# A change to a kernel

A Trainium2 kernel in raw Bass. Each change is traced through the code before it is run; then its result is given, and at the end why.

## The inputs

From the reference program:

~~~python
kernel_name = 'mk_seq_postln_d1_jaxref_r4_0c7530'
_drawn_inputs = setup_inputs
def setup_inputs(seed: int=0):
    np.random.seed(seed)
    _w = jnp.asarray
    def _L0_attn_setup():
        import jax, jax.numpy as jnp
        import numpy as np
        B, T, D = (1, 1024, 256)
        H, KD, VD = (16, 64, 64)
        MIN_THETA, MAX_THETA = (1.0, 10000.0)
        def _sin_cos(t, d, dtype):
            half = d // 2
            p = jnp.arange(half, dtype=dtype) / (half - 1)
            thetas = MIN_THETA * (MAX_THETA / MIN_THETA) ** p
            pos = jnp.arange(t, dtype=dtype)[:, None] / thetas[None, :]
            return (jnp.sin(pos), jnp.cos(pos))
        def _rope(x, sin, cos):
            d = x.shape[-1] // 2
            x_hi, x_lo = (x[..., :d], x[..., d:])
            y_lo = x_lo * cos + x_hi * sin
            y_hi = x_hi * cos - x_lo * sin
            return jnp.concatenate([y_lo, y_hi], axis=-1)
        key = jax.random.key(seed)
        k0, k1, k2 = jax.random.split(key, 3)
        x = jax.random.normal(k0, (B, T, D), dtype=jnp.float32)
        W_in = jax.random.normal(k1, ((2 * KD + VD) * H, D), dtype=jnp.float32) * 0.02
        b_in = jnp.zeros(((2 * KD + VD) * H,), dtype=jnp.float32)
        W_out = jax.random.normal(k2, (D, H * VD), dtype=jnp.float32) * 0.02
        b_out = jnp.zeros((D,), dtype=jnp.float32)
        return {'x': x, 'W_in': W_in, 'b_in': b_in, 'W_out': W_out, 'b_out': b_out}
    _L0_attn_in = _L0_attn_setup()
    def _L0_ffn_setup():
        import jax, jax.numpy as jnp
        import numpy as np
        N_EXPERTS = 16
        TOP_K = int(N_EXPERTS * 0.2)
        EPS = 1e-12
        key = jax.random.key(seed)
        ks = jax.random.split(key, 6)
        B, T, D, H, E = (4, 256, 256, 512, N_EXPERTS)
        x = jax.random.normal(ks[0], (B, T, D), dtype=jnp.float32)
        gate = jax.random.normal(ks[1], (D, E), dtype=jnp.float32)
        W1 = jax.random.normal(ks[2], (E, D, H), dtype=jnp.float32) * (1.0 / np.sqrt(D))
        b1 = jax.random.normal(ks[3], (E, H), dtype=jnp.float32) * 0.02
        W2 = jax.random.normal(ks[4], (E, H, D), dtype=jnp.float32) * (1.0 / np.sqrt(H))
        b2 = jax.random.normal(ks[5], (E, D), dtype=jnp.float32) * 0.02
        return {'x': x, 'gate': gate, 'W1': W1, 'b1': b1, 'W2': W2, 'b2': b2}
    _L0_ffn_in = _L0_ffn_setup()
    _d = {'L0_attn_x': _L0_attn_in['x'], 'L0_attn_W_in': _L0_attn_in['W_in'], 'L0_attn_b_in': _L0_attn_in['b_in'], 'L0_attn_W_out': _L0_attn_in['W_out'], 'L0_attn_b_out': _L0_attn_in['b_out'], 'L0_ffn_gate': _L0_ffn_in['gate'], 'L0_ffn_W1': _L0_ffn_in['W1'], 'L0_ffn_b1': _L0_ffn_in['b1'], 'L0_ffn_W2': _L0_ffn_in['W2'], 'L0_ffn_b2': _L0_ffn_in['b2']}
    _x0 = _d['L0_attn_x']
    _d['L0_attn_x'] = jax.random.normal(jax.random.fold_in(jax.random.key(seed), 1), (4, 1024, 256), dtype=_x0.dtype)
    del _x0
    return _d
def setup_inputs(seed=0):
    import zlib
    import numpy as np
    out = dict(_drawn_inputs(seed))
    spreads = {'L0_attn_b_in': (0.0, 0.1), 'L0_attn_b_out': (0.0, 0.1)}
    factors = {'L0_ffn_b1': 5.124, 'L0_ffn_b2': 3.541}
    for name, (base, spread) in spreads.items():
        noise = np.random.default_rng([zlib.crc32(name.encode()), seed]).standard_normal(out[name].shape)
        drawn = base * np.exp(spread * noise) if base else spread * noise
        out[name] = jnp.asarray(drawn.astype(out[name].dtype))
    for name, factor in factors.items():
        out[name] = (out[name] * factor).astype(out[name].dtype)
    return out
~~~

## The kernel

This version passes the check below. Parts that the changes do not touch are left out, as marked.

~~~python
from contextlib import ExitStack
import numpy as np
import concourse.bass as bass
from concourse import mybir
ALU = mybir.AluOpType
ACT = mybir.ActivationFunctionType
AX_X = mybir.AxisListType.X
F32 = mybir.dt.float32
F32R = mybir.dt.float32r
BF16 = mybir.dt.bfloat16
I32 = mybir.dt.int32
U32 = mybir.dt.uint32
P = 128
B, T, D = 4, 1024, 256
H, HD = 16, 64
HALF = HD // 2
NTOK = B * T
TILES = NTOK // P
TB = T // P
DK = D // P
# ... lines 21 to 69 left out
def attention_phase(nc, A, dram, shared):
# ... lines 71 to 74 left out
    with ExitStack() as ctx:
        def sb(name, shape, dt):
            return ctx.enter_context(nc.sbuf_tensor(name, shape, dt))
        def sem(name):
            return ctx.enter_context(nc.semaphore(name))
        x1 = sb("x1_now", [P, 2 * TB, D], F32)
# ... lines 81 to 83 left out
        woT = sb("woT", [P, PAIRS, D], F32)
# ... lines 85 to 134 left out
        w_raw_qk = prob[:, 0:PAIRS * 2 * D].rearrange("p (n h d) -> p n h d", n=PAIRS, h=2)
        w_raw_v = acc_flat.rearrange("p (n d) -> p n d", n=PAIRS)
        wo_raw = acc_flat.rearrange("p (r c) -> p r c", r=2)
        def x_raw(b, t):
            if b < 2:
                return x1[:, b * TB + t, :]
            if b == 2:
                return (yT, inv)[t // 4][:].rearrange("p a (i d) -> p (a i) d", d=D)[:, t % 4, :]
# ... lines 143 to 185 left out
        def _(sp):
# ... lines 187 to 195 left out
            for b in range(2):
                sp.dma_start(x1[:, b * TB:(b + 1) * TB, :], xv[b]).then_inc(x_in[b], 16)
# ... lines 198 to 208 left out
            for c, t in enumerate((yT, inv)):
                sp.dma_start(t[:].rearrange("p a (i d) -> p (a i) d", d=D),
                             xv[2][:, 4 * c:4 * c + 4, :]).then_inc(x_in[2], 16)
            sp.dma_start(v_sb[:, 0].rearrange("p t s c -> p t (s c)"), xv[3]).then_inc(x_in[3], 16)
            for t, src in ((shared["bout"], A["b_out"].rearrange("(a d) -> a d", a=1).broadcast_to([P, D])),
# ... lines 214 to 238 left out
            def part(rows, c):
                return rows[..., 512 * c:512 * c + 512]
            def put_halves(n, s, c):
# ... lines 242 to 246 left out
                for a, t in enumerate((hi, lo)):
                    sp.dma_start(part(hilo[s, a], c), part(t[:], c).bitcast(F32)).then_inc(hl_st[c], 16)
            def stack(n, s, c, second):
# ... lines 250 to 252 left out
                q_hi, k_hi, q_lo, k_lo = (part(hilo[s, a, 64 * i:64 * i + 64].rearrange("(h p) f c -> (p f) h c", h=2), c)
                                          for a in range(2) for i in range(2))
                if second:
                    for dst, src in ((q2[s][0:64, c], q_lo), (part(k2[s][0:64], c), k_hi)):
                        sp.dma_start(dst.bitcast(F32), src).then_inc(qk2_ld[c][s], 16)
                else:
                    for dst, src in ((q1[s][0:64], q_hi), (q1[s][64:P], q_hi), (k1[s][0:64], k_hi), (k1[s][64:P], k_lo)):
                        sp.dma_start(part(dst, c).bitcast(F32), src).then_inc(qk_ld[c][s], 16)
# ... lines 261 to 291 left out
            def store_x(it, b):
                sp.wait_ge(m["o_done"], 4 * it)
                sp.dma_start(row(xacc, b).rearrange("p (t d) -> p t d", d=D),
                             x1[:, b % 2 * TB:b % 2 * TB + TB, :] if isinstance(b, int) else
                             x1[:, bass.ds(b % 2 * TB, TB), :]).then_inc(m["x_st"], 16)
            def next_x(b):
                sp.wait_ge(m["x_st"], 16 * (b + 1))
                sp.dma_start(x1[:, b % 2 * TB:b % 2 * TB + TB, :], xv[b + 2]).then_inc(m["x_back"], 16)
# ... lines 300 to 323 left out
        def _(pool):
# ... lines 325 to 338 left out
            def turn(it, phase, order):
                for e, ahead in order:
# ... lines 341 to 345 left out
                    if kind == "a":
# ... lines 347 to 350 left out
                        nc.gpsimd.tensor_tensor(roped[:], rot[:, 0, :], rot[:, 1, :],
                                                ALU.subtract if half else ALU.add).then_inc(m["added"], 1)
# ... lines 353 to 364 left out
                    elif kind == "K":
# ... lines 366 to 376 left out
                        nc.gpsimd.tensor_tensor(sums, old, probs(q), ALU.add).then_inc(m["sum_p"], 1)
            turns(nc.gpsimd, turn, POOL_ORDER)
        @block.tensor
        def _(pe):
# ... lines 381 to 451 left out
            def turn(it, phase, order):
                for e, ahead in order:
# ... lines 454 to 506 left out
                    elif kind == "D":
# ... lines 508 to 523 left out
                    elif kind == "O":
                        pe.wait_ge(m["g_done"], 2 * n + q // 2 + 1)
                        for ii in range(2):
                            c0 = (2 * (q % 2) + ii) * P
                            ins = nc.tensor.matmul(t_ps[:, ii * D:(ii + 1) * D], yT[:, q // 2, c0:c0 + P],
# ... lines 529 to 533 left out
        def _(act):
            def high_halves(first, end):
                for u in range(first, end):
# ... lines 537 to 542 left out
                    nc.scalar.activation(setup_places(u)[0], src, ACT.Copy).then_inc(m["setup_hi"], 1)
            def finish_high_halves():
                high_halves(EARLY, NW + NX)
                for i, (r, c) in enumerate(WO_UNITS):
                    act.wait_ge(m["setup_tr"], NW + NX + i + 1)
                    nc.scalar.activation(woT[:, 4 * c:4 * c + 4, r * P:(r + 1) * P],
                                         setup_bank(NW + NX + i).rearrange("p (j c) -> p j c", j=4),
                                         ACT.Copy).then_inc(m["wo_ev"], 1)
# ... lines 551 to 553 left out
            def turn(it, phase, order):
                for e, ahead in order:
# ... lines 556 to 577 left out
                    elif kind == "w":
                        act.wait_ge(m["turned"], 2 * n + q + 1)
                        wait_for(act, m_ld[q], 16 * n, n - 1)
                        nc.scalar.activation(mrow[q][:], t_ps[0:8, 0:P], ACT.Copy).then_inc(m_row[q], 1)
# ... lines 582 to 584 left out
                    elif kind == "h":
# ... lines 586 to 588 left out
                        nc.scalar.activation(hi[:, q % 2, 512 * (q // 2):512 * (q // 2) + 512], roped[:],
                                             ACT.Copy).then_inc(m["hi_done"], 1)
                        if isinstance(n, int) and n == 0 and q == 1:
                            finish_high_halves()
                    elif kind == "v":
# ... lines 594 to 597 left out
                        nc.scalar.activation(v_sb[:, pairs, t:t + 2].rearrange("p t s c -> p (t s c)"), g_ps[:, q - 2, :],
                                             ACT.Copy).then_inc(m["v_taken"], 1)
                    elif kind == "N":
                        act.wait_ge(m["pv_done"], UNITS * n + (4 if q == 0 else UNITS))
                        wait_for(act, m["o_fill"], 4 * (n - 1) + 2 * q + 2, n - 1)
                        nc.scalar.activation(yT[:, q, :], y_ps[:], ACT.Copy).then_inc(m["y_taken"], 1)
                    elif kind == "d":
                        act.wait_ge(m["d_fill"], 2 * n + q + 1)
                        wait_for(act, m["g_done"], 2 * (n - 1) + q + 1, n - 1)
                        nc.scalar.activation(inv[:, q, :], t_ps[:], ACT.Copy).then_inc(m["d_taken"], 1)
            turns(nc.scalar, turn, ACT_ORDER)
        @block.vector
        def _(dve):
# ... lines 611 to 619 left out
            def v_bias():
                dve.wait_ge(m["wo_ev"], 4)
                nc.vector.tensor_scalar(vo[:], woT[:, 0, :], bias[:, 2, 0:1], None, ALU.mult).then_inc(m["vo_done"], 1)
                for p in range(1, PAIRS):
                    dve.wait_ge(m["vo_done"], p)
                    nc.vector.scalar_tensor_tensor(out=vo[:], in0=woT[:, p, :], scalar=bias[:, 2, p:p + 1], in1=vo[:],
                                                   op0=ALU.mult, op1=ALU.add).then_inc(m["vo_done"], 1)
            def turn(it, phase, order):
                for e, ahead in order:
# ... lines 629 to 643 left out
                    elif kind == "r":
# ... lines 645 to 648 left out
                        for k, (src, tab) in enumerate(((1, cos), (0, sin)) if half == 0 else ((0, cos), (1, sin))):
                            ins = nc.vector.scalar_tensor_tensor(out=rot[:, k, :], in0=g_ps[:, src, :],
                                                                 scalar=bias[:, src, bass.ds(n % PAIRS, 1)],
                                                                 in1=tab[:, cs], op0=ALU.add, op1=ALU.mult)
# ... lines 653 to 656 left out
                    elif kind == "k":
# ... lines 658 to 665 left out
                        elif q == 1:
                            ins = nc.vector.tensor_tensor(sums, probs(0)[:, :, P:512], probs(1), ALU.add)
                        else:
                            dve.wait_ge(m["sum_d"], D_SUMS * n + q)
                            ins = nc.vector.tensor_tensor(sums, sums, probs(q), ALU.add)
                        ins.then_inc(m["sum_d"], 1)
                    elif kind == "R":
                        c, i = q // 4, q % 4
                        dve.wait_ge(m["d_taken"], 2 * n + c + 1)
                        part = inv[:, c, i * P:(i + 1) * P]
                        nc.vector.reciprocal(part, part).then_inc(inv_done[c], 1)
                    elif kind == "G":
                        dve.wait_ge(inv_done[q], 4 * (n + 1))
                        dve.wait_ge(m["y_taken"], 2 * n + q + 1)
                        nc.vector.tensor_tensor(yT[:, q, :], yT[:, q, :], inv[:, q, :], ALU.mult)\
                            .then_inc(m["g_done"], 1)
                    elif kind == "o":
                        dve.wait_ge(m["o_fill"], 4 * n + q + 1)
                        wait_for(dve, m["o_done"], 4 * (n - 1) + q + 1, n - 1)
                        dve.wait_ge(m["x_back"], 16 * (n // PAIRS + 1))
                        rows = x1[:, bass.ds(n // PAIRS % 2 * TB + 2 * q, 2), :].rearrange("p t d -> p (t d)")
                        nc.vector.tensor_tensor(rows, t_ps[:], rows, ALU.add).then_inc(m["o_done"], 1)
            low_halves(0, EARLY)
            dve.wait_ge(m["tab_in"], 32)
            dve.wait_ge(m["bias_in"], 16 * 9)
            turns(nc.vector, turn, DVE_ORDER)
E_, TOPK, HID = 16, 3, 512
HK = HID // P
XIN = 4
SLOT_TILES = (NTOK * TOPK + E_ * (P - 1)) // P
SLOT_TILES += -SLOT_TILES % XIN
GRP = 4
PLACES = 4
def routing_phase(nc, A, dram, S):
    bout, gate = S["bout"], S["gate"]
    x1, w1, w2, b1T = S["x1"], S["w1"], S["w2"], S["b1T"]
    src_i, dst_i, wts, gT, etile, b2r, ident = (S[k] for k in "src_i dst_i wts gT etile b2r ident".split())
    with ExitStack() as ctx:
        def sb(name, shape, dt):
            return ctx.enter_context(nc.sbuf_tensor(name, shape, dt))
        b1row = sb("b1row", [E_, HID], F32)
        tri = sb("tri", [P, P], BF16)
        ones = sb("ones", [P, P], BF16)
        onesf = sb("onesf", [P, P], F32)
        stats = sb("stats", [P, TILES, 6], F32)
        mv = sb("mv", [P, TILES, 2], F32)
        r = [sb(f"ln_{i}", [P, TILES], F32) for i in range(5)]
        EARLY_BIASES = 10
        HOT = 8
        LG = 8
        BY_POOL = 5
        xtt = sb("xtt", [P, 2, 512], F32)
        prob = sb("gprob", [P, TILES, E_], F32)
        tmp = sb("gtmp", [P, TILES, E_], F32)
        red = sb("red", [P, 2, TILES], F32)
        top = sb("top", [P, TILES, 8], F32)
        topi = sb("topi", [P, TILES, 8], U32)
        topf = sb("topf", [P, TOPK, TILES], F32)
        io16 = sb("io16", [P, E_], F32)
        iot = sb("iot", [P, SLOT_TILES], F32)
        oh = sb("oh", [P, TOPK, TILES, E_], F32)
        hot = oh[:].rearrange("p k t e -> p (k t e)")
        hot = hot.bitcast(BF16)
        row_hot = hot[:, 0:HOT * P].rearrange("p (i c) -> p i c", i=HOT)
        row_hot_k = hot[:, HOT * P:2 * HOT * P].rearrange("p (i c) -> p i c", i=HOT)
        tile_hot = hot[:, 2 * HOT * P:HOT * (2 * P + SLOT_TILES)].rearrange("p (i c) -> p i c", i=HOT)
        mask = sb("gmask", [P, TILES, E_], F32)
        maskb = sb("gmaskb", [P, TILES, E_], BF16)
        tot = sb("tot", [P, E_, TILES], F32)
        back = tot[:].rearrange("p e t -> p (e t)")[:, 0:2 * SLOT_TILES].rearrange("p (i c) -> p i c", i=2)
        inc = sb("inc", [P, E_, TILES], F32)
        zero = sb("gzero", [P, E_ * TILES], F32)
        cnt = sb("cnt", [P, 6, E_], F32)
        cnti = sb("cnti", [P, 2, E_], I32)
        slots = sb("slots", [P, TILES, E_], F32)
        slotf = sb("slotf", [P, TOPK, TILES], F32)
        sloti = sb("sloti", [P, 3, TOPK, TILES], I32)
        row_of = sb("row_of", [P, TOPK, TILES], F32)
        tile_of = sb("tile_of", [P, TOPK, TILES], F32)
# ... lines 745 to 751 stand in the diff
        tr_ps = ctx.enter_context(nc.psum_tensor("tr_ps", [P, 2, 512], F32))
        lg_ps = ctx.enter_context(nc.psum_tensor("lg_ps", [P, 512], F32))
        b1_ps = ctx.enter_context(nc.psum_tensor("b1_ps", [P, 512], F32))
        pre_ps = ctx.enter_context(nc.psum_tensor("pre_ps", [P, 512], F32))
        all_ps = ctx.enter_context(nc.psum_tensor("all_ps", [P, 512], F32))
        lt_ps = [all_ps, pre_ps]
        lt_sb = [tmp[:].rearrange("p t e -> p (t e)"), prob[:].rearrange("p t e -> p (t e)")]
# ... lines 759 to 765 stand in the diff
        block = ctx.enter_context(nc.Block())
        @block.sync
        def _(sp):
            for b in range(B):
                sp.dma_start(x1[:, b * TB:(b + 1) * TB, :],
                             dram["xacc"][b].rearrange("p (t d) -> p t d", t=TB)).then_inc(x1_in[b], 16)
            sp.dma_start(b1row[:], A["b1"]).then_inc(m["r_small"], 16)
            sp.wait_ge(m["r_b2z"], 1)
            for i in range(4):
                sp.dma_start(b2r[32 * i:32 * i + E_, :], A["b2"]).then_inc(m["r_b2"], 16)
            for e in range(E_):
                sp.dma_start(w1[:, e], A["W1"][e].rearrange("(k p) h -> p k h", p=P)).then_inc(m["r_w"], 16)
                sp.dma_start(w2[:, e], A["W2"][e].rearrange("(k p) d -> p k d", p=P)).then_inc(m["r_w"], 16)
            xn = dram["xn"].rearrange("(t p) d -> p t d", p=P)
            for g in range(0, TILES, LG):
                sp.wait_ge(m["r_x1"], g + LG)
                sp.dma_start(xn[:, g:g + LG, :], x1[:, g:g + LG, :]).then_inc(m["r_stored"], 16)
            sp.wait_ge(m["r_stored"], 16 * TILES // LG)
            sp.wait_ge(m["r_b2"], 64)
            sp.wait_ge(m["r_w"], 32 * E_)
        @block.gpsimd
        def _(pool):
            pool.memset(b2r[:], 0.0).then_inc(m["r_b2z"], 1)
            pool.memset(tri[:], 1.0).then_inc(m["r_const"], 1)
            pool.memset(ones[:], 1.0).then_inc(m["r_const"], 1)
            pool.memset(zero[:], 0.0).then_inc(m["r_const"], 1)
            pool.iota(io16[:], pattern=[[1, E_]], base=0, channel_multiplier=0,
                      allow_small_or_imprecise_dtypes=True).then_inc(m["r_const"], 1)
            pool.iota(iot[:], pattern=[[1, SLOT_TILES]], base=0, channel_multiplier=0,
                      allow_small_or_imprecise_dtypes=True).then_inc(m["r_const"], 1)
            pool.memset(onesf[:], 1.0).then_inc(m["r_const"], 1)
            pool.memset(ident[:], 0.0).then_inc(m["r_const"], 1)
            for t, pattern, base, mult in ((ioq, [[1, P]], 0, 0), (unused, [[P, SLOT_TILES]], PLACES * NTOK + P, 1),
                                           (part, [[0, 1]], 1, 1)):
                pool.iota(t[:], pattern=pattern, base=base, channel_multiplier=mult,
                          allow_small_or_imprecise_dtypes=True).then_inc(m["r_const"], 1)
            pool.wait_ge(m["r_const"], 10)
            pool.affine_select(out=ident[:], in_=ident[:], compare_op=ALU.not_equal, fill=1.0, base=0,
                               pattern=[[-1, P]], channel_multiplier=1).then_inc(m["r_const"], 1)
            pool.affine_select(out=tri[:], in_=tri[:], compare_op=ALU.is_gt, fill=0.0, base=0,
                               pattern=[[1, P]], channel_multiplier=-1).then_inc(m["r_const"], 1)
            pool.wait_ge(m["r_bout"], 1)
            for g in range(0, TILES, LG):
# ... lines 809 to 819 stand in the diff
            nc.tensor.matmul(all_ps[:, 0:D], onesf[:], S["vo"][:], start=True, stop=True).then_inc(m["r_vo"], 1)
            pe.wait_ge(m["r_small"], 16)
            for c in range(HK):
                ins = nc.tensor.transpose(b1_ps[:, c * E_:(c + 1) * E_], b1row[:, c * P:(c + 1) * P],
                                          ident[0:E_, 0:E_])
            ins.then_inc(m["r_b1"], 1)
            def gate_logits(u):
                pe.wait_ge(m["r_xtt"], u + 1)
                if u >= 4 and u % 2 == 0:
                    pe.wait_ge(m["r_lt"], u // 2 - 1)
                x_cols = xtt[:, u % 2, :].rearrange("p (i k c) -> p i k c", i=2, k=DK)
                for k in range(DK):
                    ins = nc.tensor.matmul(lt_ps[u // 2 % 2][0:E_, (u % 2) * 256:(u % 2) * 256 + 256], gate[:, k, :],
                                           x_cols[:, :, k, :], start=(k == 0), stop=(k == DK - 1),
                                           skip_group_check=True)
                ins.then_inc(m["r_lg"], 1)
            def turn_logits(v):
                pe.wait_ge(m["r_lt"], v + 1)
                for i in range(4):
                    ins = nc.tensor.transpose(lg_ps[:, (4 * v + i) * E_:(4 * v + i + 1) * E_],
                                              lt_sb[v % 2][0:E_, i * P:(i + 1) * P], ident[0:E_, 0:E_])
                ins.then_inc(m["r_lgt"], 1)
            pe.wait_ge(m["r_bout"], 1)
            UNITS = TILES // 2
            for u in range(UNITS):
                pe.wait_ge(m["r_x1"], 2 * u + 2)
                if u >= 2:
                    pe.wait_ge(m["r_xtt"], u - 1)
                for i in range(2):
                    for k in range(DK):
                        ins = nc.tensor.transpose(tr_ps[:, u % 2, (2 * i + k) * P:(2 * i + k + 1) * P],
                                                  x1[:, 2 * u + i, k * P:(k + 1) * P], ident[:])
                ins.then_inc(m["r_xtr"], 1)
                if u >= 1:
                    gate_logits(u - 1)
                if u >= 4 and u % 2 == 0:
                    turn_logits(u // 2 - 2)
            gate_logits(UNITS - 1)
            turn_logits(UNITS // 2 - 2)
            turn_logits(UNITS // 2 - 1)
            pe.wait_ge(m["r_mask"], 1)
            pe.wait_ge(m["r_const"], 7)
            mb = maskb[:].rearrange("p t e -> p (t e)")
            nc.tensor.matmul(pre_ps[:], tri[:], mb, start=True, stop=True)
            nc.tensor.matmul(all_ps[:], ones[:], mb, start=True, stop=True).then_inc(m["r_pre"], 1)
            pe.wait_ge(m["r_g32"], 1)
            for u in range(2):
                for i in range(4):
                    g = 4 * u + i
                    ins = nc.tensor.transpose(tr_ps[:, u, i * P:(i + 1) * P],
                                              xtt[:, u, i * P:(i + 1) * P], ident[:])
# ... lines 871 to 877 stand in the diff
            pe.wait_ge(m["r_gt"], 2)
            pe.wait_ge(m["r_b2"], 64)
            for t in range(EARLY_BIASES):
                weighted_biases(t)
            last = TOPK * TILES - 1
            for i in range(last + 1):
                pe.wait_ge(m["r_oh"], i + 1)
                nc.tensor.matmul(inv_ps[:, 0:SLOT_TILES], row_hot[:, i % HOT, :], tile_hot[:, i % HOT, :],
                                 start=(i == 0), stop=(i == last), skip_group_check=True)
                pe.wait_ge(m["r_oh_k"], i + 1)
                nc.tensor.matmul(tr_ps[:, 0, 0:SLOT_TILES], row_hot_k[:, i % HOT, :],
                                 tile_hot[:, i % HOT, :], start=(i == 0), stop=(i == last),
                                 skip_group_check=True).then_inc(m["r_inv"], 1)
                if i % 4 == 0 and EARLY_BIASES + i // 4 < TILES:
                    weighted_biases(EARLY_BIASES + i // 4)
        @block.scalar
        def _(act):
            def take_logits(v):
                act.wait_ge(m["r_lg"], 2 * v + 2)
                if v >= 2:
                    act.wait_ge(m["r_lgt"], v - 1)
                nc.scalar.activation(lt_sb[v % 2][0:E_, :], lt_ps[v % 2][0:E_, :], ACT.Copy).then_inc(m["r_lt"], 1)
            def take_transposes(u):
                act.wait_ge(m["r_xtr"], u + 1)
                if u >= 2:
                    act.wait_ge(m["r_lg"], u - 1)
                nc.scalar.activation(xtt[:, u % 2, :], tr_ps[:, u % 2, :], ACT.Copy).then_inc(m["r_xtt"], 1)
                if u >= 2 and u % 2 == 0:
                    take_logits(u // 2 - 1)
            for g in range(TILES // LG):
                ts = slice(g * LG, (g + 1) * LG)
                act.wait_ge(m["r_var"], g + 1)
                nc.scalar.activation(r[0][:, ts], mv[:, ts, 1], ACT.Sqrt, bias=eps[:, 0:1]).then_inc(m["r_std"], 1)
                act.wait_ge(m["r_rs"], g + 1)
                for t in range(g * LG, (g + 1) * LG):
                    nc.scalar.activation(x1[:, t, :], x1[:, t, :], ACT.Identity, bias=r[4][:, t:t + 1],
                                         scale=r[3][:, t:t + 1]).then_inc(m["r_x1"], 1)
                    if g >= 1 and t % 2 == 1:
                        take_transposes((t - LG) // 2)
            for u in range((TILES - LG) // 2, TILES // 2):
                take_transposes(u)
            take_logits(TILES // 4 - 1)
            act.wait_ge(m["r_sub"], 1)
            nc.scalar.activation(prob[:], tmp[:], ACT.Exp).then_inc(m["r_exp"], 1)
# ... lines 922 to 935 stand in the diff
                if i >= HOT:
# ... lines 937 to 944 stand in the diff
            def link(ins):
                chain[0] += 1
                ins.then_inc(m["r_chain"], 1)
                dve.wait_ge(m["r_chain"], chain[0])
            def bc(ap, n):
                return ap.rearrange("p (t a) -> p t a", a=1).broadcast_to([P, ap.shape[1], n])
            def bt(ap, n):
                return ap.rearrange("p (t a) -> p t a", t=1).broadcast_to([P, n, ap.shape[1]])
            V = nc.vector
            V.memset(eps[:], EPS).then_inc(m["r_ln"], 1)
            dve.wait_ge(m["r_vo"], 1)
            V.tensor_tensor(bout[:], all_ps[:, 0:D], bout[:], ALU.add).then_inc(m["r_bout"], 1)
            dve.wait_ge(m["r_bout"], 1)
            for g in range(TILES // LG):
                ts = slice(g * LG, (g + 1) * LG)
                dve.wait_ge(x1_in[g], 16)
                for t in range(g * LG + BY_POOL, (g + 1) * LG):
                    V.tensor_tensor(x1[:, t, :], x1[:, t, :], bout[:], ALU.add).then_inc(m["r_bias_v"], 1)
                dve.wait_ge(m["r_bias_p"], BY_POOL * (g + 1))
                for i, t in enumerate(range(g * LG, (g + 1) * LG)):
                    if i == BY_POOL:
                        dve.wait_ge(m["r_bias_v"], (LG - BY_POOL) * (g + 1))
                    ins = V.bn_stats(stats[:, t, :], x1[:, t, :])
                link(ins)
                for t in range(g * LG, (g + 1) * LG):
                    ins = V.bn_aggr(mv[:, t, :], stats[:, t, :])
                ins.then_inc(m["r_var"], 1)
                dve.wait_ge(m["r_std"], g + 1)
                root, first, a, rs, shift = (r[i][:, ts] for i in range(5))
                link(V.reciprocal(first, root))
                link(V.tensor_tensor(a, first, first, ALU.mult))
                link(V.scalar_tensor_tensor(out=root, in0=mv[:, ts, 1], scalar=EPS, in1=a, op0=ALU.add, op1=ALU.mult))
                link(V.tensor_scalar(a, root, -0.5, 1.5, ALU.mult, ALU.add))
                link(V.tensor_tensor(rs, first, a, ALU.mult))
                V.scalar_tensor_tensor(out=shift, in0=mv[:, ts, 0], scalar=-1.0, in1=rs, op0=ALU.mult,
                                       op1=ALU.mult).then_inc(m["r_rs"], 1)
            dve.wait_ge(m["r_b1"], 1)
            V.tensor_copy(b1T[:].rearrange("p c e -> p (c e)"), b1_ps[:, 0:HK * E_])
            dve.wait_ge(m["r_lgt"], TILES // 4)
            lg = lg_ps[:].rearrange("p (t e) -> p t e", e=E_)
# ... lines 985 to 988 left out
            link(V.tensor_reduce(red[:, 0, :], prob[:], AX_X, ALU.add))
            link(V.reciprocal(red[:, 1, :], red[:, 0, :]))
            link(V.tensor_tensor(prob[:], prob[:], bc(red[:, 1, :], E_), ALU.mult))
# ... lines 992 to 997 left out
            dve.wait_ge(m["r_const"], 12)
            link(V.tensor_copy(topf[:], topi[:, :, 0:TOPK].rearrange("p t k -> p k t")))
            for k in range(TOPK):
                ins = V.tensor_tensor(oh[:, k], bt(io16[:], TILES), bc(topf[:, k, :], E_), ALU.is_equal)
            link(ins)
            link(V.tensor_tensor(mask[:], oh[:, 0], oh[:, 1], ALU.add))
            link(V.tensor_tensor(mask[:], mask[:], oh[:, 2], ALU.add))
            V.tensor_copy(maskb[:], mask[:]).then_inc(m["r_mask"], 1)
            link(V.tensor_reduce(red[:, 0, :], top[:, :, 0:TOPK], AX_X, ALU.add))
            link(V.tensor_scalar(red[:, 0, :], red[:, 0, :], 1e-12, None, ALU.max))
            link(V.reciprocal(red[:, 1, :], red[:, 0, :]))
            V.tensor_tensor(wts[:], top[:, :, 0:TOPK], bc(red[:, 1, :], TOPK), ALU.mult)
            link(V.tensor_tensor(tmp[:], prob[:], mask[:], ALU.mult))
            V.tensor_tensor(g32[:, :, 0:E_], tmp[:], bc(red[:, 1, :], E_), ALU.mult).then_inc(m["r_g32"], 1)
            dve.wait_ge(m["r_pre"], 1)
            link(V.tensor_copy(tot[:], all_ps[:].rearrange("p (t e) -> p e t", e=E_)))
            flat = "p e t -> p (e t)"
            link(V.tensor_tensor_scan(inc[:].rearrange(flat), tot[:].rearrange(flat), zero[:], 0.0, ALU.add, ALU.add))
            link(V.tensor_reduce(cnt[:, 0, :], tot[:], AX_X, ALU.add))
            link(V.tensor_scalar(cnt[:, 1, :], cnt[:, 0, :], float(P - 1), None, ALU.add))
            link(V.tensor_copy(cnti[:, 0, :], cnt[:, 1, :]))
            link(V.tensor_scalar(cnti[:, 1, :], cnti[:, 0, :], 7, None, ALU.logical_shift_right))
            link(V.tensor_copy(cnt[:, 2, :], cnti[:, 1, :]))
            link(V.tensor_tensor_scan(cnt[:, 3, :], cnt[:, 2, :], zero[:, 0:E_], 0.0, ALU.add, ALU.add))
            link(V.tensor_tensor(cnt[:, 4, :], cnt[:, 3, :], cnt[:, 2, :], ALU.subtract))
            link(V.tensor_tensor(cnt[:, 5, :], inc[:, :, TILES - 1], cnt[:, 0, :], ALU.subtract))
            link(V.scalar_tensor_tensor(out=cnt[:, 5, :], in0=cnt[:, 4, :], scalar=float(P), in1=cnt[:, 5, :],
                                        op0=ALU.mult, op1=ALU.subtract))
            link(V.tensor_tensor(inc[:], inc[:], tot[:], ALU.subtract))
            link(V.tensor_tensor(inc[:], inc[:], bc(cnt[:, 5, :], TILES), ALU.add))
            link(V.tensor_tensor(slots[:], pre_ps[:].rearrange("p (t e) -> p t e", e=E_),
                                 inc[:].rearrange("p e t -> p t e"), ALU.add))
            for k in range(TOPK):
                link(V.tensor_tensor(tmp[:], slots[:], oh[:, k], ALU.mult))
                link(V.tensor_reduce(slotf[:, k, :], tmp[:], AX_X, ALU.add))
            link(V.tensor_copy(sloti[:, 0], slotf[:]))
            V.tensor_scalar(sloti[:, 1], sloti[:, 0], P - 1, None, ALU.bitwise_and)
            link(V.tensor_scalar(sloti[:, 2], sloti[:, 0], 7, None, ALU.logical_shift_right))
# ... lines 1036 to 1049 stand in the diff
                        ins = V.tensor_scalar(ef[:], iot[0:1, :], cnt[0:1, 3, 0:1], None, ALU.is_ge)
                    else:
                        dve.wait_ge(m["r_ef"], e)
                        ins = V.scalar_tensor_tensor(out=ef[:], in0=iot[0:1, :], scalar=cnt[0:1, 3, e:e + 1], in1=ef[:],
                                                     op0=ALU.is_ge, op1=ALU.add)
                    ins.then_inc(m["r_ef"], 1)
            dve.wait_ge(m["r_ef"], E_)
            link(V.tensor_scalar(ef[:], ef[:], float(E_ - 1), None, ALU.min))
            link(V.tensor_copy(etile[:], ef[:]))
            dve.wait_ge(m["r_inv"], TOPK * TILES)
            sums, place, more = inv_ps[:, 0:SLOT_TILES], back[:, 0, :], back[:, 1, :]
            row = inc[:].rearrange("p e t -> p (e t)")[:, 0:SLOT_TILES]
            V.tensor_scalar(row, sums, -1.0, 0.0, ALU.add, ALU.max)
            link(V.tensor_scalar(more, sums, 1.0, None, ALU.max))
            link(V.reciprocal(more, more))
            link(V.tensor_tensor(more, tr_ps[:, 0, 0:SLOT_TILES], more, ALU.mult))
            link(V.tensor_scalar(src_i[:], more, 0.25, None, ALU.add))
            link(V.tensor_copy(more, src_i[:]))
            link(V.tensor_scalar(place, more, -1.0, None, ALU.add))
            V.tensor_scalar(src_i[:], place, 0.0, None, ALU.max)
            link(V.scalar_tensor_tensor(out=back[:, 1, :], in0=place, scalar=-0.5, in1=unused[:], op0=ALU.is_lt,
                                        op1=ALU.mult))
            link(V.scalar_tensor_tensor(out=place, in0=place, scalar=float(P), in1=row, op0=ALU.mult, op1=ALU.add))
            V.tensor_tensor(dst_i[:], place, back[:, 1, :], ALU.add)
            link(V.tensor_scalar(src_i[:], src_i[:], PLACES.bit_length() - 1, None, ALU.logical_shift_right))
            link(V.tensor_copy(back[:, 1, :], src_i[:]))
            V.scalar_tensor_tensor(out=src_i[:], in0=back[:, 1, :], scalar=float(P), in1=row, op0=ALU.mult, op1=ALU.add)
def expert_phase(nc, A, dram, S):
    src_i, dst_i = S["src_i"], S["dst_i"]
    w1, w2, b1T, etile, ident = S["w1"], S["w2"], S["b1T"], S["etile"], S["ident"]
    with ExitStack() as ctx:
        def sb(name, shape, dt):
            return ctx.enter_context(nc.sbuf_tensor(name, shape, dt))
        def psum(name):
            return ctx.enter_context(nc.psum_tensor(name, [P, 2, 512], F32))
        xin = sb("xin", [P, XIN, D], F32)
        xT = sb("mxT", [P, 2, D], F32)
        w1_now = sb("w1_now", [P, 2, DK, HID], F32)
        hT = sb("hT", [P, 2, HID], F32)
        y = sb("y", [P, 2, D], F32)
# ... lines 1090 to 1095 left out
        LOOPS = SLOT_TILES // XIN - 1
# ... lines 1097 to 1101 left out
        def _(pool):
# ... lines 1103 to 1108 left out
            for t in range(SLOT_TILES):
                if t + XIN < SLOT_TILES:
# ... lines 1111 to 1116 left out
            for s in range(2):
                pool.wait_ge(ys_st[s], 16 * SLOT_TILES // 2)
        @block.tensor
        def _(pe):
# ... lines 1121 to 1139 left out
            def second_layer(t, s, e):
                pe.wait_ge(m["m_hT"], done(t))
                pe.wait_ge(m["m_ytaken"], done(t - 2))
                for c in range(HK):
                    ins = nc.tensor.matmul(yo_ps[:, s, 0:D], hT[:, s, c * P:(c + 1) * P],
# ... lines 1145 to 1162 left out
            for s in range(XIN):
                step(SLOT_TILES - XIN + s, s, XIN - s)
        @block.scalar
        def _(act):
            def take_x(t, s):
                act.wait_ge(m["m_xtr"], done(t))
                act.wait_ge(m["m_h"], done(t - 2))
                nc.scalar.activation(xT[:, s, :], x_ps[:, s, 0:D], ACT.Copy).then_inc(m["m_xT"], 1)
            def take_y(t, s):
# ... lines 1172 to 1174 left out
                nc.scalar.activation(y[:, s, :], yo_ps[:, s, 0:D], ACT.Copy).then_inc(m["m_ytaken"], 1)
# ... lines 1176 to 1188 left out
            for s in range(XIN):
                step(SLOT_TILES - XIN + s, s, XIN - s)
        @block.vector
        def _(dve):
# ... lines 1193 to 1197 left out
            def take_hT(t, s):
# ... lines 1199 to 1201 left out
                for c in range(HK):
                    ins = nc.vector.tensor_scalar(hT[:, s, c * P:(c + 1) * P], h_ps[:, s, c * P:(c + 1) * P],
                                                  b1T[:, c, bass.ds(e, 1)], 0.0, ALU.add, ALU.max)
# ... lines 1205 to 1218 left out
            for s in range(XIN):
                step(SLOT_TILES - XIN + s, s, XIN - s)
def combine_phase(nc, A, dram, S, out):
    x1, wts = S["x1"], S["wts"]
# ... lines 1223 to 1226 left out
    with ExitStack() as ctx:
        def sb(name, shape, dt):
            return ctx.enter_context(nc.sbuf_tensor(name, shape, dt))
        got = sb("got", [P, AHEAD, GRP, TOPK * D], F32)
# ... lines 1231 to 1233 left out
        outb = sb("outb", [P, 2, GRP, D], F32)
# ... lines 1235 to 1243 left out
        def _(sp):
            def load(g):
                for i in range(GRP):
                    sp.dma_start(got[:, g % AHEAD, i].rearrange("p (k d) -> p k d", k=TOPK),
                                 ys[g * GRP + i][:, 0:TOPK, :]).then_inc(ld[g % AHEAD], 16)
            for g in range(AHEAD):
                load(g)
            for g in range(GROUPS):
                if g + AHEAD < GROUPS:
                    sp.wait_ge(m["c_pool"], TOPK * SUMS_P * (g + 1))
                    sp.wait_ge(m["c_dve"], TOPK * SUMS_V * (g + 1))
# ... lines 1255 to 1260 left out
        def _(pool):
            for g in range(GROUPS):
                pool.wait_ge(ld[g % AHEAD], 16 * GRP * (g // AHEAD + 1))
                pool.wait_ge(m["c_scaled"], TOPK * SUMS_P * (g + 1))
                for k in range(TOPK):
                    for n, i in enumerate(range(SUMS_V, GRP)):
                        t = g * GRP + i
                        if k:
                            pool.wait_ge(m["c_pool"], (g * TOPK + k - 1) * SUMS_P + n + 1)
                        nc.gpsimd.tensor_tensor(x1[:, t, :], got[:, g % AHEAD, i, k * D:(k + 1) * D], x1[:, t, :],
                                                ALU.add).then_inc(m["c_pool"], 1)
        @block.scalar
        def _(act):
            def scale_rows(g):
                act.wait_ge(ld[g % AHEAD], 16 * GRP * (g // AHEAD + 1))
                for k in range(TOPK):
                    for i in range(SUMS_V, GRP):
                        rows = got[:, g % AHEAD, i, k * D:(k + 1) * D]
                        t = g * GRP + i
                        nc.scalar.activation(rows, rows, ACT.Copy, scale=wts[:, t, k:k + 1])\
# ... lines 1281 to 1284 left out
            for g in range(GROUPS):
# ... lines 1286 to 1293 left out
                for i in range(GRP):
                    t = g * GRP + i
                    nc.scalar.activation(outb[:, g % 2, i, :], x1[:, t, :], ACT.Identity, bias=r[:, 4, t:t + 1],
                                         scale=r[:, 3, t:t + 1]).then_inc(m["c_out"], 1)
        @block.vector
        def _(dve):
# ... lines 1300 to 1306 left out
            def sums(g):
                dve.wait_ge(ld[g % AHEAD], 16 * GRP * (g // AHEAD + 1))
                for k in range(TOPK):
                    for i in range(SUMS_V):
                        t = g * GRP + i
                        if k:
                            dve.wait_ge(m["c_dve"], (g * TOPK + k - 1) * SUMS_V + i + 1)
                        V.scalar_tensor_tensor(out=x1[:, t, :], in0=got[:, g % AHEAD, i, k * D:(k + 1) * D],
                                               scalar=wts[:, t, k:k + 1], in1=x1[:, t, :],
                                               op0=ALU.mult, op1=ALU.add).then_inc(m["c_dve"], 1)
            def moments(g):
                for i in range(GRP):
                    t = g * GRP + i
                    if i == 0:
                        dve.wait_ge(m["c_dve"], TOPK * SUMS_V * (g + 1))
                    if i == SUMS_V:
                        dve.wait_ge(m["c_pool"], TOPK * SUMS_P * (g + 1))
                    ins = V.bn_stats(stats[:, t, :], x1[:, t, :])
# ... lines 1325 to 1328 left out
            def scales(g):
# ... lines 1330 to 1333 left out
                link(V.tensor_tensor(a, first, first, ALU.mult))
                link(V.scalar_tensor_tensor(out=root, in0=mv[:, ts, 1], scalar=EPS, in1=a, op0=ALU.add, op1=ALU.mult))
                link(V.tensor_scalar(a, root, -0.5, 1.5, ALU.mult, ALU.add))
                link(V.tensor_tensor(rs, first, a, ALU.mult))
                V.scalar_tensor_tensor(out=shift, in0=mv[:, ts, 0], scalar=-1.0, in1=rs, op0=ALU.mult,
                                       op1=ALU.mult).then_inc(m["c_rs"], 1)
# ... lines 1340 to 1345 left out
def post_ln_block(nc, A, dram, out):
    with ExitStack() as ctx:
        def sb(name, shape, dt):
            return ctx.enter_context(nc.sbuf_tensor(name, shape, dt))
        S = {"vo": sb("vo", [P, D], F32),
             "bout": sb("bout", [P, D], F32), "gate": sb("gate_sb", [P, DK, E_], F32),
             "small_in": ctx.enter_context(nc.semaphore("small_in"))}
        attention_phase(nc, A, dram, S)
        S.update(x1=sb("x1", [P, TILES, D], F32), src_i=sb("src_i", [P, SLOT_TILES], I32), dst_i=sb("dst_i", [P, SLOT_TILES], I32),
                 wts=sb("wts", [P, TILES, TOPK], F32),
                 gT=sb("gT", [P, 2 * 512], F32), etile=sb("etile", [1, SLOT_TILES], I32),
                 b2r=sb("b2r", [P, D], F32), ident=sb("ident2", [P, P], F32))
        with ExitStack() as inner:
            S["w1"] = inner.enter_context(nc.sbuf_tensor("w1", [P, E_, DK, HID], F32))
            S["w2"] = inner.enter_context(nc.sbuf_tensor("w2", [P, E_, HK, D], F32))
            S["b1T"] = inner.enter_context(nc.sbuf_tensor("b1T", [P, HK, E_], F32))
# ... lines 1362 to 1364 left out
def scratch(nc):
    shapes = {"xsplit": [B, P, 2 * DK * T], "wsplit": [PAIRS + PAIRS // 2, P, 2 * DK * 256], "xacc": [B, P, TB * D], "hilo": [2, 2, P, 2, T], "xn": [NTOK, D],
              "ys": [PLACES * NTOK + SLOT_TILES * P, D]}
# ... lines 1368 to 1379 left out
def kernel(**inputs):
# ... lines 1381 to 1391 left out
    out = nc.dram_tensor("out_0_dram", (B, T, D), F32, kind="ExternalOutput").ap()
# ... lines 1393 to 1395 left out
~~~

## The check

Each version is built for the chip and then run in the instruction-level simulator with its race detector on. The run must end, and the outputs must be finite and agree with the reference within bounds. A version can fail by a data race, a semaphore race, a deadlock, NaN or inf, wrong values, a read of memory that it has not written, or a refusal by the build. The simulator fills memory that was never written with NaN and refuses most reads of bytes that still belong to an earlier tile.

## Change 1, to the kernel above

~~~diff
--- before.py
+++ after.py
@@ -745,7 +745,6 @@
         part = sb("part", [P, 1], F32)
         unused = sb("unused", [P, SLOT_TILES], F32)
         ioq = sb("ioq", [P, P], BF16)
-        biases = xtt[:, :, 0:D]
         g32 = xtt[:].rearrange("p a (t e) -> p (a t) e", e=32)
         ef = sb("ef", [1, SLOT_TILES], F32)
         eps = sb("eps", [P, 1], F32)
@@ -759,7 +758,7 @@
         inv_ps = ctx.enter_context(nc.psum_tensor("inv_ps", [P, 512], F32))
         bb_ps = ctx.enter_context(nc.psum_tensor("bb_ps", [P, 512], F32))
         x1_in = [ctx.enter_context(nc.semaphore(f"x1_in{b}")) for b in range(B)]
-        names = ("r_slots r_ef r_oh r_oh_a r_oh_k r_bb_sb r_inv r_stored r_bb r_bbadd r_w r_small r_const r_chain "
+        names = ("r_slots r_ef r_oh r_oh_a r_oh_k r_inv r_stored r_bb r_bbadd r_w r_small r_const r_chain "
                  "r_ln r_var r_std r_x1 r_xtr r_xtt r_lg r_lt r_lgt r_vo r_b1 r_bout r_bias_p r_bias_v r_rs r_sub "
                  "r_exp r_mask r_pre r_g32 r_gtr r_gt r_b2z r_b2").split()
         m = {k: ctx.enter_context(nc.semaphore(k)) for k in names}
@@ -809,11 +808,13 @@
                 pool.wait_ge(x1_in[g // LG], 16)
                 for t in range(g, g + BY_POOL):
                     nc.gpsimd.tensor_tensor(x1[:, t, :], x1[:, t, :], bout[:], ALU.add).then_inc(m["r_bias_p"], 1)
-            pool.wait_ge(m["r_stored"], 16 * TILES // LG)
-            for t in range(TILES):
-                pool.wait_ge(m["r_bb_sb"], t + 1)
-                nc.gpsimd.tensor_tensor(x1[:, t, :], biases[:, t % 2, :], x1[:, t, :], ALU.add)\
-                    .then_inc(m["r_bbadd"], 1)
+            pool.wait_ge(m["r_slots"], 1)
+            for i in range(TOPK * TILES):
+                t, k = i // TOPK, i % TOPK
+                if i >= HOT:
+                    pool.wait_ge(m["r_inv"], i - HOT + 1)
+                nc.gpsimd.tensor_scalar(tile_hot[:, i % HOT, :], ioq[:, 0:SLOT_TILES], tile_of[:, k, t:t + 1],
+                                        part[:, 0:1], ALU.is_equal, ALU.mult).then_inc(m["r_oh"], 1)
         @block.tensor
         def _(pe):
             pe.wait_ge(m["r_const"], 12)
@@ -871,7 +872,7 @@
                 ins.then_inc(m["r_gtr"], 1)
             def weighted_biases(t):
                 if t >= 2:
-                    pe.wait_ge(m["r_bb_sb"], t - 1)
+                    pe.wait_ge(m["r_bbadd"], t - 1)
                 r0 = 32 * (t % 4)
                 nc.tensor.matmul((lg_ps, bb_ps)[t % 2][:, 0:D], gT[r0:r0 + 32, (t // 4) * P:(t // 4 + 1) * P],
                                  b2r[r0:r0 + 32, :], start=True, stop=True).then_inc(m["r_bb"], 1)
@@ -922,14 +923,6 @@
             for u in range(2):
                 act.wait_ge(m["r_gtr"], u + 1)
                 nc.scalar.activation(gT[:, 512 * u:512 * u + 512], tr_ps[:, u, :], ACT.Copy).then_inc(m["r_gt"], 1)
-            def take_biases(t):
-                act.wait_ge(m["r_bb"], t + 1)
-                if t >= 2:
-                    act.wait_ge(m["r_bbadd"], t - 1)
-                nc.scalar.activation(biases[:, t % 2, :], (lg_ps, bb_ps)[t % 2][:, 0:D], ACT.Copy)\
-                    .then_inc(m["r_bb_sb"], 1)
-            for t in range(EARLY_BIASES):
-                take_biases(t)
             for i in range(TOPK * TILES):
                 t, k = i // TOPK, i % TOPK
                 act.wait_ge(m["r_oh_a"], i + 1)
@@ -937,8 +930,6 @@
                     act.wait_ge(m["r_inv"], i - HOT + 1)
                 nc.scalar.activation(row_hot_k[:, i % HOT, :], row_hot[:, i % HOT, :], ACT.Copy,
                                      scale=float(PLACES * t + k + 1)).then_inc(m["r_oh_k"], 1)
-                if i % 4 == 3 and EARLY_BIASES + i // 4 < TILES:
-                    take_biases(EARLY_BIASES + i // 4)
         @block.vector
         def _(dve):
             chain = [0]
@@ -1036,14 +1027,19 @@
             V.tensor_copy(row_of[:], sloti[:, 1])
             V.tensor_copy(tile_of[:], sloti[:, 2]).then_inc(m["r_slots"], 1)
             dve.wait_ge(m["r_slots"], 1)
+            dve.wait_ge(m["r_stored"], 16 * TILES // LG)
+            def add_biases(t):
+                dve.wait_ge(m["r_bb"], t + 1)
+                V.tensor_tensor(x1[:, t, :], (lg_ps, bb_ps)[t % 2][:, 0:D], x1[:, t, :], ALU.add)\
+                    .then_inc(m["r_bbadd"], 1)
             for i in range(TOPK * TILES):
                 t, k = i // TOPK, i % TOPK
                 if i >= HOT:
                     dve.wait_ge(m["r_inv"], i - HOT + 1)
                 V.tensor_scalar(row_hot[:, i % HOT, :], ioq[:], row_of[:, k, t:t + 1], None, ALU.is_equal)\
                     .then_inc(m["r_oh_a"], 1)
-                V.tensor_scalar(tile_hot[:, i % HOT, :], ioq[:, 0:SLOT_TILES], tile_of[:, k, t:t + 1],
-                                part[:, 0:1], ALU.is_equal, ALU.mult).then_inc(m["r_oh"], 1)
+                if k == 2:
+                    add_biases(t)
                 if i % (TOPK * TILES // E_) == 0:
                     e = i // (TOPK * TILES // E_)
                     if e == 0:
~~~

### Trace

1. The diff, hunk by hunk.
 - Hunk 1 drops `biases`, a view of `xtt`; `g32`, the other view, stays.
 - Hunk 2 drops semaphore `r_bb_sb`.
 - Hunk 3 (Pool): the 32 adds into `x1` go, along with their wait on `r_stored`. In their place come 96 `tensor_scalar` writes of `tile_hot` into a ring of `HOT` = 8, with a wait on `r_slots` and, from `i` = 8, on `r_inv`, incrementing `r_oh`.
 - Hunk 4 (PE): `weighted_biases(t)` waits on `r_bbadd` in place of `r_bb_sb`. Banks `lg_ps` and `bb_ps`.
 - Hunks 5 and 6 (ScalarE): `take_biases` goes, both the ten early calls and those inside the loop.
 - Hunk 7 (DVE): gains a wait on `r_stored` and `add_biases(t)`, which reads `lg_ps` or `bb_ps`, updates `x1[:, t, :]` and increments `r_bbadd`. It is called when `k == 2`. The `tile_hot` write leaves this engine.

2. Hunks 1 and 2, leftover names. Does any printed line still use `biases` or `r_bb_sb`? The Pool, PE and ScalarE uses are all removed or replaced in the diff. `x1`'s bias source is now the PSUM bank itself. Nothing is left dangling.

3. Pool operands. `tile_hot` is a bf16 view in SBUF, `ioq` is bf16 in SBUF, `tile_of[:, k, t:t + 1]` and `part[:, 0:1]` are fp32 [P, 1] in SBUF. There is no PSUM operand, so the rule that GpSimd cannot touch PSUM is respected. The two pointer scalars share a dtype.
 Size: 4096·3 + 16·127 = 14320, and 14320 // 128 = 111, padded to a multiple of 4: `SLOT_TILES` = 112, so `ioq[:, 0:112]` fits in 128 columns.

4. Who writes those inputs first? `ioq` and `part` come from Pool iotas. The seven increments before them plus three make 10, and Pool itself passes `pool.wait_ge(m["r_const"], 10)`, so both are complete even across Q7 cores. `tile_of` is written by the DVE copy carrying `.then_inc(m["r_slots"], 1)`, and Pool waits `r_slots >= 1`.
 `tile_hot` lies over `oh`, whose last DVE reads are linked products before the slots are finished; the same wait covers that. The inputs are ordered.

5. Ring reuse on Pool. At `i` = 8 slot 0 is rewritten after `r_inv >= 1`; at `i` = 50 slot 2 after `r_inv >= 43`; at `i` = 95 slot 7 after `r_inv >= 88`. The increment sits on the second matmul of trip `i`, after both reads of that slot, and matmuls complete in program order according to the Trainium skill (TensorE page). The reuse is safe wherever PE actually gets to increment.

6. `x1` in `add_biases`. The DVE waits for `r_stored >= 16 * TILES // LG` = 64, so all four stores of `x1` to `xn` have landed in full. PE reads `x1` only in the transposes, finished before `r_lgt` reaches 8, which the DVE waited for earlier. The operand mix is one PSUM tensor and one SBUF tensor with an fp32 SBUF output, which the Trainium skill (PSUM page) permits for VectorE.

7. The two bias banks. `weighted_biases(t)` writes bank `t % 2`. With `t >= 2` it waits for `r_bbadd >= t - 1`, meaning `add_biases(t - 2)` has read the same bank. `add_biases(t)` waits `r_bb >= t + 1`. Each bank alternates write and read, so PE and DVE do not meet in one bank. This handshake holds two tiles in flight and no more.

8. With only two banks, can PE get through its early calls? The PE order is `for t in range(EARLY_BIASES): weighted_biases(t)` with `EARLY_BIASES = 10`, and only then the loop whose matmuls do `.then_inc(m["r_inv"], 1)`. That constant is unchanged. The ten early calls need:
 - t = 0, 1: no wait on `r_bbadd`.
 - t = 2: `r_bbadd >= 1`.
 - t = 3: `r_bbadd >= 2`.
 - t = 4: `r_bbadd >= 3`.
 - t = 9: `r_bbadd >= 8`.

9. Now the DVE. `add_biases(t)` runs at `k == 2`, so at `i = 3t + 2`: t = 0 at 2, t = 1 at 5, t = 2 at 8. The only increments of `r_bbadd` are here, since Pool's are removed.
 - `i` = 0 to 7: no wait on `r_inv`. `add_biases(0)` needs `r_bb >= 1` and `add_biases(1)` needs `r_bb >= 2`; PE supplies both without waiting on `r_bbadd`. After `i` = 7, `r_bbadd` = 2.
 - `i` = 8: `dve.wait_ge(m["r_inv"], i - HOT + 1)` asks for `r_inv >= 1`. This comes before the row write and before `add_biases(2)`.

10. Where is PE at that moment? With `r_bbadd` = 2 it passes t = 2 and t = 3 and stops in `weighted_biases(4)` on `pe.wait_ge(m["r_bbadd"], 3)`. `r_inv` is still 0, because the loop with the one-hot matmuls has not begun. The DVE needs `r_inv` = 1 to reach `add_biases(2)`, and PE needs `add_biases(2)` to reach its first `r_inv` increment. That is a closed cycle.

11. Could another engine break it? Pool fills `tile_hot` for `i` = 0 to 7 and then waits for `r_inv >= 1` too. ScalarE copies `row_hot_k` for `i` = 0 to 7, then waits on `r_oh_a >= 9`, which the DVE gives only after its own blocked wait. Neither increments `r_bbadd` or `r_inv`.
 The DVE's `ef` work at `i` = 0 and 6 waits on `r_ef`, its own count, and lies before the block. Nothing frees the cycle.

12. Was this cycle present before? There ScalarE ran `take_biases` for all ten early tiles before its one-hot loop, and Pool added them in a loop of its own waiting on neither `r_oh` nor `r_inv`. The drain did not depend on the ring, so PE could finish ten early tiles. The change ties that drain to a loop gated by `r_inv` while the ten early calls remain.

13. Weighing. Steps 3 to 7 show the new data accesses to be ordered, and no race or illegal operand appears before the block. The cycle of steps 8 to 11 depends on no timing: PE stops at t = 4 and the DVE at `i` = 8 on every schedule. The forecast is a deadlock in the routing phase, with Pool and ScalarE also left waiting.

Verdict before the run: it deadlocks (chance of passing: 2 in 100).

### Result

The version deadlocked.

~~~text
DeadlockException: Deadlock detected!
simulate(): machine quiescent with 64 timeline(s) still parked — deadlock:
  core 0 I-10852: parked on SemWait { wait: SyncWait { sync_type: semaphore, id: 182, ant_name: Some("r_inv"), wait_mode: sem_ge_imm, wait_value: Some(1), wait_reg: None }, receive_overhead_ns: 35 }
  core 0 I-11247: parked on SemWait { wait: SyncWait { sync_type: semaphore, id: 185, ant_name: Some("r_bbadd"), wait_mode: sem_ge_imm, wait_value: Some(3), wait_reg: None }, receive_overhead_ns: 29 }
[cut]
~~~

## Trying a fix

Step 10 found it: `r_bbadd` 3 is PE's wait in `weighted_biases(4)`; `r_inv` 1 is the ring wait of the DVE or Pool (the cut message names no engine). PE needs fewer early tiles, then one per `TOPK` trips, since the old pace would leave 26 to 31 unwritten.

~~~diff
--- before.py
+++ after.py
@@ -711,5 +711,5 @@
         mv = sb("mv", [P, TILES, 2], F32)
         r = [sb(f"ln_{i}", [P, TILES], F32) for i in range(5)]
-        EARLY_BIASES = 10
+        EARLY_BIASES = 2
         HOT = 8
         LG = 8
@@ -890,6 +890,6 @@
                                  tile_hot[:, i % HOT, :], start=(i == 0), stop=(i == last),
                                  skip_group_check=True).then_inc(m["r_inv"], 1)
-                if i % 4 == 0 and EARLY_BIASES + i // 4 < TILES:
-                    weighted_biases(EARLY_BIASES + i // 4)
+                if i % TOPK == 0 and EARLY_BIASES + i // TOPK < TILES:
+                    weighted_biases(EARLY_BIASES + i // TOPK)
         @block.scalar
         def _(act):
~~~

PE trip i = 3j issues tile j + 2 and waits for `add_biases(j)`, at DVE trip 3j + 2. That trip needs only `r_inv >= 3j - 5`, while PE has already issued the increment to 3j + 1. The tile's product came at PE trip 3j - 6, or early for j below 2. Tile 31 comes at trip 87. The cycle is gone and all 32 tiles are covered. The remaining risk is a race in the new Pool or DVE operations, which the deadlock could have hidden. Chance of passing: 90 in 100.

The patched version failed with a data race.

~~~text
RaceCondition: Single-core race (core 0)
READ(oh) without proper synchronization with prior op WRITE(oh) which is DVE instruction #1880, but this READ is only synchronized with DVE instructions through #1879.
Prior Instruction I-12384 : DVE TensorScalarPtr wait:S[r_stored]>=64 out=[dt.bfloat16@oh_set:[[3072, 128], [1, 128]]] in=[dt.bfloat16@ioq_set:[[128, 128], [1, 128]], dt.float32@row_of_set:[[96, 128], [1, 1]]] op0=AluOpType.is_equal reverse0=False op1=AluOpType.bypass reverse1=False apply_transpose=False is_tensor_scalar_addr=False is_scalar_tensor_tensor=False is_tensor_tensor_scan=False negate_second_output=False  update:S[r_oh_a]++1
[cut]
~~~

### A second try, on top of the first

The first fault is gone: the deadlock no longer shows, and a race that it hid does. The message's earlier operation is the DVE's write of `row_hot`, with `r_oh_a` incremented. The reader's name is cut. PE's first product in each trip waits only for `r_oh`. Before the change the DVE gave that count after `row_hot` and then `tile_hot`, so it covered both. Hunk 3 moved `tile_hot` and `r_oh` to Pool, so `r_oh >= i + 1` no longer orders PE behind the DVE's row write. That fits synchronization through #1879 against a write that is #1880. The repair has to give that product the count of `row_hot`, `r_oh_a >= i + 1`. The second product already waits for `r_oh_k`, which follows ScalarE's wait on `r_oh_a`.

~~~diff
--- before.py
+++ after.py
@@ -883,4 +883,5 @@
             last = TOPK * TILES - 1
             for i in range(last + 1):
+                pe.wait_ge(m["r_oh_a"], i + 1)
                 pe.wait_ge(m["r_oh"], i + 1)
                 nc.tensor.matmul(inv_ps[:, 0:SLOT_TILES], row_hot[:, i % HOT, :], tile_hot[:, i % HOT, :],
~~~

Each first product now waits for both writers of its operands. The new wait adds no cycle, because the same trip's `r_oh_k` already implies `r_oh_a >= i + 1`. Ring reuse stays ordered by `r_inv`, whose increment follows both products and ScalarE's copy. The DVE gives `r_oh_a` in order, so its later increments cannot disturb the count. The remaining risk is a further hidden race around `x1` or the two bias banks, though their counts trace cleanly. Chance of passing: 92 in 100.

The patched version passed the check.

It was not run on a chip. Each try cures the fault that it names. The race concerned the first row write, so the second run tested little of the new pace; the last run carried it through. The old pace would indeed never issue tiles 26 to 31, but it would also deadlock sooner: `add_biases(11)`, at DVE trip 35, would wait for the product of PE trip 36, which needs a row that the DVE writes only at its own trip 36. Given up: eight early bias products.

## Why change 1 failed

The rule comes from the code: a wait is met only if its increment can be reached without anything that the waiter does after that wait. Before the change, the early bias tiles were drained without any wait on the one-hot ring. A chip would hang too, since the cycle lies in the semaphore program.

The second rule: a count given by a compute instruction orders the compute that its own engine finished before giving it, and what that engine had itself waited for. Pool's `r_oh` thus still carries the DVE's work up to `r_slots`, but not the row write after it. One DVE queue once put both one-hot writes before that count.

The trace in hindsight. The forecast was right, by the real cause. Steps 8 to 10 decided it, and they hold. Step 11's search for a way out holds as well. One detail of step 11 is false, and nothing rests on it: the `ef` work waits on `r_ef` at `i` = 6 but not at `i` = 0, where the `e == 0` branch has no wait.

One omission: step 5 checked the reuse of `tile_hot` but never asked what still orders the PE's first read of `row_hot` once Pool increments `r_oh`. Step 13's "new data accesses to be ordered" leaves that old read out. The race lay behind the deadlock, and the run of the first try showed it; the patched version has the `r_oh_a` wait. The deciding steps rest on printed lines.

To carry over. When a PSUM drain moves into a loop gated by another ring's semaphore, count how many producer calls precede the first increment of that ring against the banks available plus the drains that run before the loop's first wait on the ring. Here that is two banks and two drains, so the fifth call, `weighted_biases(4)`, blocks. When an increment moves to another engine, list every buffer its old wait also ordered.
